# A change to a kernel

A Trainium2 kernel in raw Bass. Each change is traced through the code before it is run; then its result is given, and at the end why.

## The inputs

From the reference program:

~~~python
kernel_name = 'mk_adaln_ffn_d2_seqx_r8_7aae25'
~~~

The reference program's inputs, by name, type and shape:

~~~text
x: float32 [32, 32, 512]
condB_codebook: float32 [32]
itok_B_0_23: int32 [32]
L0_cond_weight: float32 [512, 512]
L0_cond_scale_log: float32 [512, 4, 1]
L0_cond_lora_A: float32 [64, 512]
L0_cond_lora_B: float32 [512, 64]
L0_ffn_weight_q4: int32 [8192, 16]
L0_ffn_weight_scale: float32 [8192, 1]
L0_ffn_bias: float32 [512]
L1_cond_W: float32 [512, 512]
L1_cond_b: float32 [512]
L1_cond_lora_As: float32 [32, 512, 16]
L1_cond_lora_Bs: float32 [32, 16, 512]
L1_ffn_W_gate: float16 [1792, 512]
L1_ffn_W_up: float16 [1792, 512]
L1_ffn_W_down: float16 [512, 1792]
~~~

## The kernel

This version passes the check below. Parts that the changes do not touch are left out, as marked.

~~~python
from contextlib import ExitStack
import concourse.bass as bass
from concourse import mybir
F32 = mybir.dt.float32
F32R = mybir.dt.float32r
F16 = mybir.dt.float16
BF16 = mybir.dt.bfloat16
I32 = mybir.dt.int32
ALU = mybir.AluOpType
ACT = mybir.ActivationFunctionType
AX_X = mybir.AxisListType.X
P = 128
T = 1024
D = 512
KT = D // P
NH = 2
N = T // NH
CODES = 32
CG = 4
RANK0 = 64
LORA0 = 32.0 / 64.0
GRP = 32
WARM_START = 5
WARM_MORE = 2
TINY = 1e-8
LIMIT = 3.4028234663852886e38
BEYOND = 64.0
R1 = 16
LORA1 = 32.0 / 16.0
SLOTS = 32
B = 32
TB = T // B
GB = P // R1
NG = B // GB
TG = GB * TB
M = 1792
MT = M // P
LAST_SLOT = 2
C_ID = 0
C_TRI = C_ID + P
C_IOTA = C_TRI + CODES
C_OWN = C_IOTA + CODES
C_BM = C_OWN + CODES
C_N = C_BM + TG
FIXED = 5
LOW, HIGH = slice(0, 2), slice(2, 4)
RING_LOW = ((0, LOW), (1, LOW), (0, HIGH), (1, HIGH), (0, LOW))
MORE_LOW, MORE_HIGH = (1, LOW), (0, HIGH)
RING_HIGH = ((1, HIGH), (0, LOW), (1, LOW), (0, HIGH), (1, HIGH))
MORE_MAX = CODES - 1 - FIXED
def build_program(nc, a, out):
    ctx = ExitStack()
    with ctx:
        def sb(name, shape, dt, stack=ctx):
            return stack.enter_context(nc.sbuf_tensor(name, shape, dt))
        def sem(name):
            return ctx.enter_context(nc.semaphore(name))
        con = sb("con", [P, C_N], F32)
        ones = sb("ones", [CODES, P], F32)
        codes_in = sb("codes_in", [1, CODES + 1], F32)
# ... lines 61 to 85 left out
        bias0 = sb("bias0", [P, KT], F32)
        bias1 = sb("bias1", [P, KT], F32)
        slot = sb("slot", [P, NG + 1], I32)
        slots = sb("slots", [1, B], I32)
        spare = sb("spare", [CODES, 2], F32)
        row16 = sb("row16", [P, NG], I32)
        row = sb("row", [P, NG], I32)
        x = sb("x", [P, KT, T], F32)
        wg_raw = sb("wg_raw", [P, KT, M], F16)
        wu_raw = sb("wu_raw", [P, KT, M], F16)
        w1_hi = sb("w1_hi", [P, KT, D], F32R)
        w1_lo = sb("w1_lo", [P, KT, D], F32R)
        ad_m = sb("ad_m", [P, 2 * TG], F32)
        ad_mhi = sb("ad_mhi", [P, 2 * TG], F32R)
        ad_mlo = sb("ad_mlo", [P, 2 * TG], F32R)
        def zone(name, size, *uses):
            got = []
            for use in uses:
                with ExitStack() as part:
                    got.append([sb(n, s, d, part) for n, s, d in use])
            sb(name, [P, size], F32)
            return got
        (w2t_hi, w2t_lo), (bd_hi, bd_lo) = zone(
            "zone_w2t", 2 * KT * D,
            [("w2t_hi", [P, KT - 1, D], F32R), ("w2t_lo", [P, KT - 1, D], F32R)],
            [("bd_hi", [P, NG, D], F32R), ("bd_lo", [P, NG, D], F32R)])
        (above,), (w01_hi, w01_lo), (ad_hi, ad_lo) = zone(
            "zone_above", 2 * KT * D,
            [("above", [P, 2, KT, D], F32R)],
            [("w01_hi", [P, KT, D], F32R), ("w01_lo", [P, KT, D], F32R)],
            [("ad_hi", [P, KT, D], F32R), ("ad_lo", [P, KT, D], F32R)])
        (w0, q, w2t, dsb), (w01,), (wc_hi, wc_lo, wd_raw), (gu_w, d_w) = zone(
            "zone_l0", 4 * KT * D,
            [("w0", [P, KT, D], F32), ("q", [P, KT, D], F32), ("w2t", [P, KT, D], F32), ("dsb", [P, KT, D], F32)],
            [("w01", [P, KT, D], F32)],
            [("wc_hi", [P, KT, D], F32R), ("wc_lo", [P, KT, D], F32R), ("wd_raw", [P, MT, D], F16)],
            [("gu_w", [P, 2, 2, KT, P], F32R), ("d_w", [P, 3, D], F32R)])
        (lora, idle, _, q4, s2, lev), (x_hi, x_lo), (c_hi, c_lo) = zone(
            "zone_x", 2 * KT * T,
            [("lora", [P, 2 * D], F32), ("idle", [P, N], BF16),
             ("beside_x_hi", [P, KT * T - 2 * D - N // 2], F32),
             ("q4", [P, 2, D], I32), ("s2", [P, 2, D], F32), ("lev", [P, KT, D], I32)],
            [("x_hi", [P, KT, T], F32R), ("x_lo", [P, KT, T], F32R)],
            [("c_hi", [P, KT, T], F32R), ("c_lo", [P, KT, T], F32R)])
        ((w1_raw, ad_raw, bd_raw), (x1_hi, x1_lo), (h, h_hi, h_lo, gact)) = zone(
            "zone_x1", 2 * KT * T,
            [("w1_raw", [P, KT, D], F32), ("ad_raw", [P, B, KT * R1], F32), ("bd_raw", [P, NG, D], F32)],
            [("x1_hi", [P, KT, T], F32R), ("x1_lo", [P, KT, T], F32R)],
            [("h", [P, 2, N], F32), ("h_hi", [P, 3, N], F32R), ("h_lo", [P, 3, N], F32R),
             ("gact", [P, 2, N], F32)])
        bank = [ctx.enter_context(nc.psum_tensor(f"bank{i}", [P, N], F32)) for i in range(8)]
        acc, delta, wc = bank[0:4], bank[4:8], bank[4:8]
        codes_in_ready, con_in, slog_in, lora_in, q4_in, s2_in = (sem(n) for n in (
            "codes_in_ready", "con_in", "slog_in", "lora_in", "q4_in", "s2_in"))
        w0_in = [sem(f"w0_in{i}") for i in range(KT)]
        x_in = [sem(f"x_in{i}") for i in range(KT)]
        w1_in, slot_in, bias_in, gate_up_in, down_in = (sem(n) for n in (
            "w1_in", "slot_in", "bias_in", "gate_up_in", "down_in"))
        ad_in, ad_late_in, slots_in, mask_in = sem("ad_in"), sem("ad_late_in"), sem("slots_in"), sem("mask_in")
        bd_in = [sem(f"bd_in{i}") for i in range(NG)]
        stored = sem("stored")
        names = ("tiny", "ones_set", "idle_set", "codes_made", "code_read", "sum_done", "last_done", "scale_made",
                 "rscale_made", "code0_made", "base_made", "delta_made", "dsb_made", "q_sum", "q_made", "first_scaled", "above_first", "above_low", "above_high",
                 "diag_made", "diag_act", "diag_first", "lora_padded", "low_used", "high_used", "place_made", "jump_made",
                 "levels", "w2t_made", "coded_made", "quant", "w01_hi_made", "w01_lo_made", "w2t_hi_made",
                 "w2t_lo_made", "row_made", "x_hi_made", "x_lo_made", "w1_hi_made", "w1_lo_made", "bd_hi_made",
                 "bd_lo_made", "ad_hi_made", "ad_lo_made", "wc_done", "wc_hi_made", "wc_lo_made", "x1_done",
                 "x1_made", "x1_hi_made", "x1_lo_made", "low_done", "ad_m_made", "ad_mhi_made", "ad_mlo_made",
                 "c_done", "c_hi_made", "c_lo_made", "gu_w_made", "d_w_made", "gate_done", "up_done",
                 "gact_made", "h_made", "h_hi_made", "h_lo_made", "down_done", "out_made", "jump_read",
                 "jump_hi_made", "jump_lo_made", "more_made", "rank_made", "more_low", "more_high")
        s = {n: sem(n) for n in names}
        block = ctx.enter_context(nc.Block())
        @block.sync
        def _(sp):
            sp.dma_start(codes_in[0:1, 0:CODES], a["codebook"]).then_inc(codes_in_ready, 16)
            sp.dma_start(lora[0:RANK0, :], a["lora"]).then_inc(lora_in, 16)
            for t in range(KT):
                sp.dma_start(w0[:, t, :], a["w0"][t]).then_inc(w0_in[t], 16)
            sp.dma_start(q4[:, :, :], a["q4"].rearrange("(w p) n -> p w n", p=P)).then_inc(q4_in, 16)
            for w in range(2):
                src = a["s2"][w * 8:(w + 1) * 8, :].unsqueeze(1).to_broadcast([8, 16, D])
                sp.dma_start(s2[:, w, :], src).then_inc(s2_in, 16)
            sp.dma_start(slots[:, :], a["slots"]).then_inc(slots_in, 16)
# ... lines 170 to 172 left out
            sp.dma_start(slot[:, :], a["slot"]).then_inc(slot_in, 16)
            sp.dma_start(con[:, C_BM:C_N], a["con"][:, C_BM:C_N]).then_inc(mask_in, 16)
            sp.dma_start(bias0[:, :], a["bias0"]).then_inc(bias_in, 16)
            sp.dma_start(bias1[:, :], a["bias1"]).then_inc(bias_in, 16)
            sp.wait_ge(slots_in, 16)
            for b in range(B // 2):
                slot_of = sp.value_load(slots[0:1, b:b + 1], min_val=0, max_val=SLOTS - 1)
                sp.dma_start(ad_raw[:, b, :], a["lora1_a"][bass.ds(slot_of, 1), :, :].rearrange("o p n -> (o p) n")
                             ).then_inc(ad_in, 16)
            sp.dma_start(wg_raw[:, :, :], a["wg"].rearrange("(k p) m -> p k m", p=P)).then_inc(gate_up_in, 16)
            sp.dma_start(wu_raw[:, :, :], a["wu"].rearrange("(k p) m -> p k m", p=P)).then_inc(gate_up_in, 16)
            sp.wait_ge(s["wc_done"], KT)
            sp.dma_start(wd_raw[:, :, :], a["wd"].rearrange("(t p) n -> p t n", p=P)).then_inc(down_in, 16)
            for m in range(KT):
# ... lines 187 to 193 left out
        def _(pool):
            pool.memset(lora[RANK0:P, :], 0.0).then_inc(s["lora_padded"], 1)
            pool.wait_ge(s["lora_padded"], 1)
            def first_of_loop(i, src, col):
                pool.tensor_scalar(diag[:, i, :], con[:, C_ID:C_ID + P], src[:, col:col + 1], None, ALU.mult
                                   ).then_inc(s["diag_made"], 1)
# ... lines 200 to 211 left out
            pool.wait_ge(slot_in, 16)
            pool.tensor_scalar(row16[:, :], slot[:, 0:NG], float(R1), 0.0, ALU.mult, ALU.add).then_inc(s["row_made"], 1)
            pool.wait_ge(s["row_made"], 1)
            pool.tensor_tensor(row[:, :], row16[:, :], slot[:, NG:NG + 1].to_broadcast([P, NG]), ALU.add
                               ).then_inc(s["row_made"], 1)
            pool.wait_ge(s["row_made"], 2)
            for g in range(NG):
                pool.indirect_dma_start(bd_raw[:, g, :], None, a["lora1_b"],
                                        bass.IndirectOffsetOnAxis(ap=row[:, g:g + 1], axis=0)).then_inc(bd_in[g], 16)
        @block.scalar
        def _(act):
            act.dma_start(slog[:, :], a["slog"]).then_inc(slog_in, 16)
            act.dma_start(con[:, 0:C_BM], a["con"][:, 0:C_BM]).then_inc(con_in, 16)
            act.wait_ge(s["ones_set"], 1)
            act.activation(spare[:, 0:1], ones[:, 0:1], ACT.Exp)
            act.wait_ge(slog_in, 16)
            act.activation(scale[:, :], slog[:, :], ACT.Exp).then_inc(s["scale_made"], 1)
            def diagonal_part(i, col):
                src, at = (jump, col + CODES) if i == 0 else (jump_lo, col)
                act.activation(diag[:, i, :], con[:, C_ID:C_ID + P], ACT.Copy,
                               scale=src[:, bass.ds(at, 1)]).then_inc(s["diag_made"], 1)
            def diagonal(e):
                act.wait_ge(s["high_used"], e - 3)
                diagonal_part(0, e)
                diagonal_part(1, e)
            def fixed_part(e, i, src, col):
                act.activation(diag_fixed[:, e, i, :], con[:, C_ID:C_ID + P], ACT.Copy, scale=src[:, col:col + 1]
                               ).then_inc(s["diag_act"], 1)
            def first_part(i, src, col):
                act.activation(diag_fixed[:, 0, i, :], con[:, C_ID:C_ID + P], ACT.Copy, scale=src[:, col:col + 1]
                               ).then_inc(s["diag_first"], 1)
            def lora_scaled(t):
                act.wait_ge(s["q_sum"], t + 1)
                act.activation(dsb[:, t, :], delta[t][:, :], ACT.Copy, scale=LORA0).then_inc(s["dsb_made"], 1)
            def first_scaled(g):
                at = slice(g * P, (g + 1) * P)
                return act.activation(q[:, 0, at], q[:, 0, at], ACT.Copy, scale=rscale[:, g:g + 1])
            def by_scale(t):
                act.wait_ge(s["q_sum"], t + 1)
                for g in range(CG):
                    at = slice(g * P, (g + 1) * P)
                    ins = act.activation(q[:, t, at], q[:, t, at], ACT.Copy, scale=rscale[:, t * CG + g:t * CG + g + 1])
                ins.then_inc(s["q_made"], 1)
            act.wait_ge(s["scale_made"], 1)
            act.wait_ge(s["code0_made"], 1)
            act.activation(base0[:, :], scale[:, :], ACT.Copy, scale=code0[:, 0:1]).then_inc(s["base_made"], 1)
            act.wait_ge(s["rscale_made"], 1)
            act.wait_ge(s["q_sum"], 1)
# ... lines 260 to 263 left out
            steps = slice(CODES, 2 * CODES)
            act.activation(jump_hi[:, :], bank[1][:, steps], ACT.Copy, scale=rpeak[:, 0:1]).then_inc(s["jump_hi_made"], 1)
            act.activation(jump[:, steps], bank[1][:, steps], ACT.Copy, scale=rpeak[:, 0:1]).then_inc(s["jump_read"], 1)
            act.activation(jump[:, 0:CODES], bank[1][:, 0:CODES], ACT.Copy, scale=rhalf[:, 0:1]
                           ).then_inc(s["jump_read"], 1)
# ... lines 269 to 285 left out
            def w2t_high(t):
                act.wait_ge(s["w2t_made"], t + 1)
                act.activation(w2t_hi[:, t - 1, :], w2t[:, t, :], ACT.Copy).then_inc(s["w2t_hi_made"], 1)
            def coded(t):
                if t < 2:
                    act.wait_ge(s["more_low"], more + 1)
                else:
                    act.wait_ge(s["high_used"], more + (2 + FIXED))
                for g in range(CG):
                    at, col = slice(g * P, (g + 1) * P), slice(t * CG + g, t * CG + g + 1)
                    ins = act.activation(w01[:, t, at], acc[t][:, at], ACT.Identity, bias=base0[:, col],
                                         scale=scale[:, col])
                ins.then_inc(s["coded_made"], 1)
            def w01_high(t):
                act.wait_ge(s["quant"], t + 1)
                act.activation(w01_hi[:, t, :], w01[:, t, :], ACT.Copy).then_inc(s["w01_hi_made"], 1)
            def x_high(n, k):
                act.wait_ge(x_in[k], 16)
                act.activation(x_hi[:, k, n * N:(n + 1) * N], x[:, k, n * N:(n + 1) * N], ACT.Copy
                               ).then_inc(s["x_hi_made"], 1)
            def w1_high(k):
                act.activation(w1_hi[:, k, :], w1_raw[:, k, :], ACT.Copy).then_inc(s["w1_hi_made"], 1)
            act.wait_ge(s["base_made"], 1)
            coded(0)
# ... lines 310 to 321 left out
            for k in range(KT):
                act.wait_ge(s["wc_done"], k + 1)
                act.wait_ge(s["w01_lo_made"], KT - 1)
                act.activation(wc_hi[:, k, :], wc[k][:, :], ACT.Copy, scale=2.0 / 15.0).then_inc(s["wc_hi_made"], 1)
            for k in range(KT):
                x_high(1, k)
            act.wait_ge(w1_in, 16)
            for k in range(KT):
                w1_high(k)
            for k in range(KT):
                if k == 0:
                    act.wait_ge(ad_in, 16 * (B // 2))
                    act.wait_ge(ad_late_in, 16 * (B // 2))
                act.activation(ad_hi[:, k, :].rearrange("p (b r) -> p b r", r=R1), ad_raw[:, :, k * R1:(k + 1) * R1],
                               ACT.Copy).then_inc(s["ad_hi_made"], 1)
            for g in range(NG):
                act.wait_ge(bd_in[g], 16)
                act.activation(bd_hi[:, g, :], bd_raw[:, g, :], ACT.Copy).then_inc(s["bd_hi_made"], 1)
            act.activation(spare[:, 1:2], ones[:, 0:1], ACT.Silu)
            act.wait_ge(s["w1_lo_made"], KT)
            act.wait_ge(s["ad_lo_made"], KT)
            act.wait_ge(s["bd_lo_made"], NG)
            def x1_high(i):
                n, m = i // KT, i % KT
                act.wait_ge(s["x1_made"], i + 1)
                act.activation(x1_hi[:, m, n * N:(n + 1) * N], x[:, m, n * N:(n + 1) * N], ACT.Copy
                               ).then_inc(s["x1_hi_made"], 1)
            def low_high(n):
                act.wait_ge(s["ad_m_made"], n + 1)
                if n:
                    act.wait_ge(s["c_done"], KT)
                act.activation(ad_mhi[:, :], ad_m[:, :], ACT.Copy).then_inc(s["ad_mhi_made"], 1)
            def c_high(i):
                n, m = i // KT, i % KT
                act.wait_ge(s["c_done"], i + 1)
                act.activation(c_hi[:, m, n * N:(n + 1) * N], bank[KT * n + m][:, :], ACT.Identity,
                               bias=bias1[:, m:m + 1]).then_inc(s["c_hi_made"], 1)
            for i in range(NH * KT):
                x1_high(i)
            low_high(0)
            act.wait_ge(bias_in, 32)
            for m in range(KT):
                c_high(m)
            low_high(1)
            act.wait_ge(gate_up_in, 32)
            def gate_weights(u, parity, col, first=False):
                if not first:
                    act.wait_ge(s["gate_done"], u - 1)
                act.activation(gu_w[:, parity, 0, :, :], wg_raw[:, :, bass.ds(col, P)], ACT.Copy
                               ).then_inc(s["gu_w_made"], 1)
            def up_weights(u, parity, col, first=False):
                if not first:
                    act.wait_ge(s["up_done"], u - 1)
                act.activation(gu_w[:, parity, 1, :, :], wu_raw[:, :, bass.ds(col, P)], ACT.Copy
                               ).then_inc(s["gu_w_made"], 1)
            for u in range(2):
                gate_weights(u, u, u * P, True)
                up_weights(u, u, u * P, True)
            for m in range(KT, 2 * KT):
                c_high(m)
            def hidden_last(u, parity):
                act.wait_ge(s["gate_done"], u + 1)
                act.wait_ge(s["h_made"], u - 1)
                act.activation(gact[:, parity, :], bank[2 * parity][:, :], ACT.Silu).then_inc(s["gact_made"], 1)
                act.wait_ge(s["h_made"], u + 1)
                act.activation(h_hi[:, LAST_SLOT, :], h[:, parity, :], ACT.Copy).then_inc(s["h_hi_made"], 1)
            def hidden(u, col2, parity, more=True):
                act.wait_ge(s["gate_done"], u + 1)
                if not (isinstance(u, int) and u < 2):
                    act.wait_ge(s["h_made"], u - 1)
                act.activation(gact[:, parity, :], bank[2 * parity][:, :], ACT.Silu).then_inc(s["gact_made"], 1)
# ... lines 393 to 395 left out
                if not (isinstance(u, int) and u < 2):
                    act.wait_ge(s["down_done"], u - 1)
                act.activation(h_hi[:, parity, :], h[:, parity, :], ACT.Copy).then_inc(s["h_hi_made"], 1)
                if more:
                    up_weights(u + 2, parity, col2)
            act.wait_ge(s["c_done"], 2 * KT)
            for n in range(NH):
                base = n * MT
# ... lines 404 to 414 left out
        def _(dve):
            steps = [0]
            def mark(ins):
                steps[0] += 1
                ins.then_inc(s["tiny"], 1)
                return steps[0]
            def after(number):
                dve.wait_ge(s["tiny"], number)
            def link(ins):
                after(mark(ins))
# ... lines 425 to 450 left out
            while d:
# ... lines 452 to 456 left out
                elif d == CODES // 16:
                    after(rpeak_made)
                    dve.tensor_scalar(code0[:, :], halved[:, 0:1], rpeak[:, 0:1], None, ALU.mult).then_inc(s["code0_made"], 1)
                else:
                    dve.wait_ge(s["scale_made"], 1)
# ... lines 462 to 467 left out
                d //= 2
            def diagonal_sum(col, i, src, mask):
                return dve.scalar_tensor_tensor(out=pick[:, i, :], in0=src[0:CODES, :], scalar=1.0,
                                                in1=con[0:CODES, mask:mask + CODES], op0=ALU.mult, op1=ALU.mult,
                                                accum_out=col[:, :])
# ... lines 473 to 487 left out
            def add_lora(t):
                dve.wait_ge(w0_in[t], 16)
                dve.wait_ge(s["delta_made"], t + 1)
                dve.scalar_tensor_tensor(out=q[:, t, :], in0=delta[t][:, :], scalar=LORA0, in1=w0[:, t, :],
                                         op0=ALU.mult, op1=ALU.add).then_inc(s["q_sum"], 1)
            def levels(high):
                w = lev[:, high:KT:2, :]
                if high:
                    dve.tensor_scalar(w, q4[:, :, :], 4, 15, ALU.logical_shift_right, ALU.bitwise_and
                                      ).then_inc(s["levels"], 1)
                else:
                    dve.tensor_scalar(w, q4[:, :, :], 15, None, ALU.bitwise_and).then_inc(s["levels"], 1)
            def compare_first(t):
                parity, place_of = RING_LOW[0]
                dve.tensor_scalar(above[:, parity, place_of.start + t, :], q[:, t, :], jump[:, 0:1], None, ALU.is_gt
                                  ).then_inc(s["above_first"], 1)
            def compare_low(e):
                parity, place_of = RING_LOW[e]
                if e >= 4:
                    dve.wait_ge(s["low_used"], e - 3)
                dve.tensor_scalar(above[:, parity, place_of, :], q[:, LOW, :], jump[:, e:e + 1], None, ALU.is_gt
                                  ).then_inc(s["above_low"], 1)
            def compare_high(e):
                parity, place_of = RING_HIGH[e]
                if e == 0:
                    dve.wait_ge(s["low_used"], 4)
                elif e == 1:
                    dve.wait_ge(s["low_used"], 5)
                elif e == 2:
                    dve.wait_ge(s["more_low"], more + 1)
                else:
                    dve.wait_ge(s["high_used"], more + (e - 1))
                dve.tensor_scalar(above[:, parity, place_of, :], q[:, HIGH, :], jump[:, e:e + 1], None, ALU.is_gt
                                  ).then_inc(s["above_high"], 1)
            def compare_more(e):
# ... lines 523 to 530 left out
                for i in range(2):
                    dve.wait_ge(s["q_made"], i + 1)
                    dve.tensor_scalar(above[:, parity, place_of.start + i, :], q[:, 2 + i, :], jump[:, bass.ds(e, 1)],
                                      None, ALU.is_gt).then_inc(s["more_high"], 1)
            def scaled(t):
                tile = q[:, t, :].rearrange("p (g n) -> p g n", g=CG)
                dve.wait_ge(s["q_sum"], t + 1)
                return mark(dve.tensor_tensor(
                    tile, tile, rscale[:, t * CG:(t + 1) * CG].unsqueeze(2).to_broadcast([P, CG, P]), ALU.mult))
# ... lines 540 to 547 left out
            def dequantised(t):
                dve.scalar_tensor_tensor(out=w2t[:, t, :], in0=lev[:, t, :], scalar=-7.5, in1=s2[:, t // 2, :],
                                         op0=ALU.add, op1=ALU.mult).then_inc(s["w2t_made"], 1)
            def w2t_low(t):
                dve.wait_ge(s["w2t_hi_made"], t)
                dve.tensor_tensor(w2t_lo[:, t - 1, :], w2t[:, t, :], w2t_hi[:, t - 1, :].bitcast(F32), ALU.subtract
                                  ).then_inc(s["w2t_lo_made"], 1)
            dve.wait_ge(s["jump_read"], 2)
            after(second_scaled)
# ... lines 557 to 569 left out
            def w01_low(t):
                dve.wait_ge(s["w01_hi_made"], t)
                dve.tensor_tensor(w01_lo[:, t, :], w01[:, t, :], w01_hi[:, t, :].bitcast(F32), ALU.subtract
                                  ).then_inc(s["w01_lo_made"], 1)
            def with_lora(t):
                dve.wait_ge(s["coded_made"], t + 1)
                dve.wait_ge(s["dsb_made"], t + 1)
                dve.tensor_tensor(w01[:, t, :], w01[:, t, :], dsb[:, t, :], ALU.add).then_inc(s["quant"], 1)
            def x_low(n, k):
                at = slice(n * N, (n + 1) * N)
                dve.wait_ge(s["x_hi_made"], n * KT + k + 1)
                dve.tensor_tensor(x_lo[:, k, at], x[:, k, at], x_hi[:, k, at].bitcast(F32), ALU.subtract
                                  ).then_inc(s["x_lo_made"], 1)
            compare_high(0)
            dve.wait_ge(q4_in, 16)
# ... lines 585 to 610 left out
            for k in range(KT):
                dve.wait_ge(s["wc_hi_made"], k + 1)
                if k == 0:
                    dve.wait_ge(s["quant"], KT)
                dve.scalar_tensor_tensor(out=wc_lo[:, k, :], in0=wc[k][:, :], scalar=2.0 / 15.0,
                                         in1=wc_hi[:, k, :].bitcast(F32), op0=ALU.mult, op1=ALU.subtract
                                         ).then_inc(s["wc_lo_made"], 1)
            for k in range(KT):
                x_low(1, k)
            for k in range(KT):
                dve.wait_ge(s["w1_hi_made"], k + 1)
                dve.tensor_tensor(w1_lo[:, k, :], w1_raw[:, k, :], w1_hi[:, k, :].bitcast(F32), ALU.subtract
                                  ).then_inc(s["w1_lo_made"], 1)
            for k in range(KT):
                dve.wait_ge(s["ad_hi_made"], k + 1)
                dve.tensor_tensor(ad_lo[:, k, :].rearrange("p (b r) -> p b r", r=R1), ad_raw[:, :, k * R1:(k + 1) * R1],
                                  ad_hi[:, k, :].bitcast(F32).rearrange("p (b r) -> p b r", r=R1), ALU.subtract
                                  ).then_inc(s["ad_lo_made"], 1)
            for g in range(NG):
                dve.wait_ge(s["bd_hi_made"], g + 1)
                dve.tensor_tensor(bd_lo[:, g, :], bd_raw[:, g, :], bd_hi[:, g, :].bitcast(F32), ALU.subtract
                                  ).then_inc(s["bd_lo_made"], 1)
            def x1_sum(i):
                n, m = i // KT, i % KT
                at = x[:, m, n * N:(n + 1) * N]
                dve.wait_ge(s["x1_done"], i + 1)
                dve.scalar_tensor_tensor(out=at, in0=bank[KT * n + m][:, :], scalar=bias0[:, m:m + 1], in1=at,
                                         op0=ALU.add, op1=ALU.add).then_inc(s["x1_made"], 1)
            def x1_low(i):
                n, m = i // KT, i % KT
                dve.wait_ge(s["x1_hi_made"], i + 1)
                dve.tensor_tensor(x1_lo[:, m, n * N:(n + 1) * N], x[:, m, n * N:(n + 1) * N],
                                  x1_hi[:, m, n * N:(n + 1) * N].bitcast(F32), ALU.subtract).then_inc(s["x1_lo_made"], 1)
            def low_mask(n):
                dve.wait_ge(mask_in, 16)
                dve.wait_ge(s["low_done"], n + 1)
                if n:
                    dve.wait_ge(s["ad_mlo_made"], 1)
                mask = con[:, C_BM:C_BM + TG].unsqueeze(1).to_broadcast([P, 2, TG])
                dve.tensor_tensor(ad_m[:, :].rearrange("p (g t) -> p g t", g=2),
                                  bank[KT * n + 3][:, :].rearrange("p (g t) -> p g t", g=2), mask, ALU.mult
                                  ).then_inc(s["ad_m_made"], 1)
                dve.wait_ge(s["ad_mhi_made"], n + 1)
                dve.tensor_tensor(ad_mlo[:, :], ad_m[:, :], ad_mhi[:, :].bitcast(F32), ALU.subtract
                                  ).then_inc(s["ad_mlo_made"], 1)
            def c_low(i):
                n, m = i // KT, i % KT
                dve.wait_ge(s["c_hi_made"], i + 1)
                dve.scalar_tensor_tensor(out=c_lo[:, m, n * N:(n + 1) * N], in0=bank[KT * n + m][:, :],
                                         scalar=bias1[:, m:m + 1], in1=c_hi[:, m, n * N:(n + 1) * N].bitcast(F32),
                                         op0=ALU.add, op1=ALU.subtract).then_inc(s["c_lo_made"], 1)
            dve.wait_ge(bias_in, 32)
            for n in range(NH):
                for i in range(n * KT, (n + 1) * KT):
                    x1_sum(i)
                    if i % KT:
                        x1_low(i - 1)
# ... lines 668 to 672 left out
            def down_weights(u, parity, t):
                if not (isinstance(u, int) and u < 2):
                    dve.wait_ge(s["down_done"], u - 1)
                dve.tensor_copy(d_w[:, parity, :].unsqueeze(1), wd_raw[:, bass.ds(t, 1), :]).then_inc(s["d_w_made"], 1)
            for m in range(KT, 2 * KT):
                c_low(m)
            dve.wait_ge(down_in, 16)
            dve.wait_ge(s["c_done"], 2 * KT)
            def hidden(u, t, parity):
                dve.wait_ge(s["gact_made"], u + 1)
                dve.wait_ge(s["up_done"], u + 1)
                if not (isinstance(u, int) and u < 2):
                    dve.wait_ge(s["h_lo_made"], u - 1)
                dve.tensor_tensor(h[:, parity, :], gact[:, parity, :], bank[2 * parity + 1][:, :], ALU.mult
                                  ).then_inc(s["h_made"], 1)
                down_weights(u, parity, t)
                dve.wait_ge(s["h_hi_made"], u + 1)
                dve.tensor_tensor(h_lo[:, parity, :], h[:, parity, :], h_hi[:, parity, :].bitcast(F32), ALU.subtract
                                  ).then_inc(s["h_lo_made"], 1)
            def hidden_last(u, t, parity):
                dve.tensor_copy(d_w[:, LAST_SLOT, :].unsqueeze(1), wd_raw[:, bass.ds(t, 1), :]).then_inc(s["d_w_made"], 1)
                dve.wait_ge(s["gact_made"], u + 1)
                dve.wait_ge(s["up_done"], u + 1)
                dve.wait_ge(s["h_lo_made"], u - 1)
                dve.tensor_tensor(h[:, parity, :], gact[:, parity, :], bank[2 * parity + 1][:, :], ALU.mult
                                  ).then_inc(s["h_made"], 1)
                dve.wait_ge(s["h_hi_made"], u + 1)
                dve.tensor_tensor(h_lo[:, LAST_SLOT, :], h[:, parity, :], h_hi[:, LAST_SLOT, :].bitcast(F32), ALU.subtract
                                  ).then_inc(s["h_lo_made"], 1)
            def out_sum_last():
                for m in range(KT):
                    dve.wait_ge(s["last_done"], m + 1)
                    dve.tensor_tensor(x[:, m, N:T], bank[KT + m][:, :], x[:, m, N:T], ALU.add).then_inc(s["out_made"], 1)
            def out_sum(n):
                for m in range(KT):
                    at = x[:, m, n * N:(n + 1) * N]
                    if m < KT - 1:
                        dve.wait_ge(s["sum_done"], (KT - 1) * n + m + 1)
                    else:
                        dve.wait_ge(s["down_done"], (n + 1) * MT)
                    dve.tensor_tensor(at, bank[KT + m][:, :], at, ALU.add).then_inc(s["out_made"], 1)
# ... lines 714 to 727 left out
        def _(pe):
            def keep_warm(count):
                one = nc.const_aps.tensor(1.0, [P, N], BF16)
                for _ in range(count):
                    pe.matmul(bank[0][:, :], one[:, 0:P], one[:, :], start=True, stop=True)
# ... lines 733 to 738 left out
            keep_warm(WARM_MORE)
            pe.matmul(bank[0][:, :], idle[:, 0:P], idle[:, :], start=True, stop=True).then_inc(s["more_low"], 1)
            pe.wait_ge(s["code_read"], 1)
            for i in range(2):
                pe.matmul(acc[2 + i][:, :], idle[:, 0:P], idle[:, :], start=True, stop=False, skip_group_check=True
                          ).then_inc(s["high_used"], 1)
            def lora_product(t):
                pe.matmul(delta[t][:, :], lora[:, D + t * P:D + (t + 1) * P], lora[:, 0:D], start=True, stop=True
                          ).then_inc(s["delta_made"], 1)
# ... lines 748 to 756 left out
            def add_first(t):
                pe.wait_ge(s["above_first"], 2 - t)
                parity, place_of = RING_LOW[0]
                for part in range(2):
                    pe.wait_ge(s["diag_first"], part + 1)
                    mm = pe.matmul(acc[t][:, :], diag_fixed[:, 0, part, :], above[:, parity, place_of.start + t, :],
                                   start=(part == 0), stop=False, skip_group_check=True)
                return mm
            def add_fixed(e, tiles, ring, used):
                for part in range(2):
                    if e == 0:
                        pe.wait_ge(s["diag_first"], part + 1)
                    else:
                        pe.wait_ge(s["diag_act"], 2 * (e - 1) + part + 1)
                    parity, place_of = ring[e]
                    for i, t in enumerate(tiles):
                        mm = pe.matmul(acc[t][:, :], diag_fixed[:, e, part, :], above[:, parity, place_of.start + i, :],
                                       start=False, stop=False, skip_group_check=True)
                mm.then_inc(s[used], 1)
            def add_part(t, where):
                parity, place_of = where
                for part in range(2):
                    mm = pe.matmul(acc[t][:, :], diag[:, part, :], above[:, parity, place_of.start + t % 2, :],
                                   start=False, stop=False, skip_group_check=True)
                return mm
            def add_more(e):
                pe.wait_ge(s["diag_made"], 2 * e - 8)
                pe.wait_ge(s["above_low"], e)
                add_part(0, MORE_LOW)
                add_part(1, MORE_LOW).then_inc(s["more_low"], 1)
                pe.wait_ge(s["more_high"], 2 * e - 9)
                add_part(2, MORE_HIGH)
                pe.wait_ge(s["more_high"], 2 * e - 8)
                add_part(3, MORE_HIGH).then_inc(s["high_used"], 1)
# ... lines 791 to 801 left out
            for e in range(FIXED):
                pe.wait_ge(s["above_high"], e + 1)
                add_fixed(e, (2, 3), RING_HIGH, "high_used")
            def three(dst, w_hi, w_lo, v_hi, v_lo, start, stop):
                pe.matmul(dst, w_hi, v_hi, start=start, stop=False)
                pe.matmul(dst, w_hi, v_lo, start=False, stop=False)
                return pe.matmul(dst, w_lo, v_hi, start=False, stop=stop)
            for t in range(KT):
# ... lines 810 to 813 left out
                else:
                    pe.wait_ge(s["w2t_lo_made"], t)
                    pe.wait_ge(s["w01_lo_made"], t)
                for k in range(KT):
                    at = slice(k * P, (k + 1) * P)
                    if t == 0:
                        pe.matmul(wc[k][:, :], w01[:, 0, at], w2t[:, 0, :], start=True, stop=False)
                    else:
                        mm = three(wc[k][:, :], w01_hi[:, t, at], w01_lo[:, t, at],
                                   w2t_hi[:, t - 1, :], w2t_lo[:, t - 1, :], False, t == KT - 1)
                    if t == KT - 1:
                        mm.then_inc(s["wc_done"], 1)
            for k in range(KT):
                pe.wait_ge(s["wc_hi_made"], k + 1)
                pe.wait_ge(s["wc_lo_made"], k + 1)
                pe.wait_ge(s["x_lo_made"], k + 1)
                for m in range(KT):
                    mm = three(bank[m][:, :], wc_hi[:, k, m * P:(m + 1) * P], wc_lo[:, k, m * P:(m + 1) * P],
                               x_hi[:, k, 0:N], x_lo[:, k, 0:N], k == 0, k == KT - 1)
                    if k == KT - 1:
                        mm.then_inc(s["x1_done"], 1)
            for m in range(KT):
                for k in range(KT):
                    pe.wait_ge(s["x_lo_made"], KT + k + 1)
                    mm = three(bank[KT + m][:, :], wc_hi[:, k, m * P:(m + 1) * P], wc_lo[:, k, m * P:(m + 1) * P],
                               x_hi[:, k, N:T], x_lo[:, k, N:T], k == 0, k == KT - 1)
                mm.then_inc(s["x1_done"], 1)
            for n in range(NH):
                pe.wait_ge(s["x1_lo_made"], (n + 1) * KT)
                for gg in range(2):
                    g = 2 * n + gg
                    for k in range(KT):
                        mm = three(bank[KT * n + 3][:, gg * TG:(gg + 1) * TG], ad_hi[:, k, g * P:(g + 1) * P],
                                   ad_lo[:, k, g * P:(g + 1) * P], x1_hi[:, k, g * TG:(g + 1) * TG],
                                   x1_lo[:, k, g * TG:(g + 1) * TG], k == 0, k == KT - 1)
                mm.then_inc(s["low_done"], 1)
                for m in range(KT):
                    if m == KT - 1:
                        pe.wait_ge(s["ad_m_made"], n + 1)
                    for k in range(KT):
                        three(bank[KT * n + m][:, :], w1_hi[:, k, m * P:(m + 1) * P], w1_lo[:, k, m * P:(m + 1) * P],
                              x1_hi[:, k, n * N:(n + 1) * N], x1_lo[:, k, n * N:(n + 1) * N], k == 0, False)
                    pe.wait_ge(s["ad_mlo_made"], n + 1)
                    for gg in range(2):
                        g = 2 * n + gg
                        mm = three(bank[KT * n + m][:, gg * TG:(gg + 1) * TG], bd_hi[:, g, m * P:(m + 1) * P],
                                   bd_lo[:, g, m * P:(m + 1) * P], ad_mhi[:, gg * TG:(gg + 1) * TG],
                                   ad_mlo[:, gg * TG:(gg + 1) * TG], False, gg == 1)
                    mm.then_inc(s["c_done"], 1)
            def gate_up(u, parity, n):
                tok = slice(n * N, (n + 1) * N)
                for part in range(2):
                    pe.wait_ge(s["gu_w_made"], 2 * u + part + 1)
                    if not (isinstance(u, int) and u < 2):
                        if part == 0:
                            pe.wait_ge(s["h_made"], u - 1)
                    for k in range(KT):
                        w = gu_w[:, parity, part, k, :]
                        pe.matmul(bank[2 * parity + part][:, :], w, c_hi[:, k, tok], start=(k == 0), stop=False)
                        mm = pe.matmul(bank[2 * parity + part][:, :], w, c_lo[:, k, tok], start=False,
                                       stop=(k == KT - 1))
                    mm.then_inc(s["up_done" if part else "gate_done"], 1)
            def down_part(m, slot):
                w = d_w[:, slot, m * P:(m + 1) * P]
                pe.matmul(bank[KT + m][:, :], w, h_hi[:, slot, :], start=False, stop=False, skip_group_check=True)
                return pe.matmul(bank[KT + m][:, :], w, h_lo[:, slot, :], start=False, stop=(slot == LAST_SLOT),
                                 skip_group_check=True)
            def down_last(u):
                for number in (u, u + 1):
                    pe.wait_ge(s["d_w_made"], number)
                    pe.wait_ge(s["h_hi_made"], number)
                    pe.wait_ge(s["h_lo_made"], number)
                    if number == u:
                        down_part(0, 0)
                        down_part(1, 0)
                for m in range(KT):
                    if m >= 2:
                        down_part(m, 0)
                    down_part(m, LAST_SLOT).then_inc(s["last_done"], 1)
            def down(u, parity, first=False, last=False):
                pe.wait_ge(s["d_w_made"], u + 1)
                pe.wait_ge(s["h_hi_made"], u + 1)
                pe.wait_ge(s["h_lo_made"], u + 1)
                for m in range(KT):
# ... lines 898 to 902 left out
                    if last and m < KT - 1:
                        mm.then_inc(s["sum_done"], 1)
                mm.then_inc(s["down_done"], 1)
            for n in range(NH):
                base = n * MT
# ... lines 908 to 911 left out
                if n:
                    pe.wait_ge(s["out_made"], KT)
                else:
                    pe.wait_ge(s["c_lo_made"], 2 * KT)
                down(base, 0, first=True)
                with pe.Fori(1, MT // 2 - n) as i:
                    gate_up(base + 2 * i, 0, n)
                    down(base + 2 * i - 1, 1)
                    gate_up(base + 2 * i + 1, 1, n)
                    down(base + 2 * i, 0)
                if n == 0:
                    gate_up(base + MT, 0, n + 1)
                    down(base + MT - 1, 1, last=True)
                else:
                    gate_up(base + MT - 2, 0, n)
                    gate_up(base + MT - 1, 1, n)
                    down(base + MT - 3, 1)
                    down_last(base + MT - 1)
def host_constants(np):
    con = np.zeros((P, C_N), np.float32)
    con[:, C_ID:C_ID + P] = np.eye(P)
    rows, toks = np.arange(P)[:, None], np.arange(TG)[None, :]
    con[:, C_BM:C_BM + TG] = np.where(rows // R1 == toks // TB, LORA1, 0.0)
    tri = np.tril(np.ones((CODES, CODES - 1)))
    con[:CODES, C_TRI:C_TRI + CODES - 1] = tri
    con[:CODES, C_OWN:C_OWN + CODES - 1] = tri - BEYOND * np.eye(CODES, CODES - 1)
    con[:CODES, C_OWN + CODES - 1] = BEYOND
    con[:, C_IOTA:C_IOTA + CODES] = np.arange(1, CODES + 1)
    return con
def kernel(**inputs):
    import numpy as np
    import concourse.bacc as bacc
    from concourse import mybir as mb
    from concourse.bass_utils import run_bass_kernel_spmd as run
    v = {k: np.asarray(x) for k, x in inputs.items()}
    arrays = {
        "codebook": v["condB_codebook"].reshape(1, CODES),
        "slog": v["L0_cond_scale_log"].reshape(2, P, 2, CG).transpose(1, 0, 2, 3).reshape(P, KT * CG),
        "lora": np.concatenate([v["L0_cond_lora_A"], v["L0_cond_lora_B"].reshape(2, P, 2, RANK0).transpose(
            3, 0, 2, 1).reshape(RANK0, D)], axis=1),
        "con": host_constants(np),
        "w0": v["L0_cond_weight"].reshape(2, P, 2, D).transpose(0, 2, 1, 3).reshape(KT, P, D),
        "slot": np.concatenate([np.repeat(v["itok_B_0_23"], R1).reshape(NG, P).T,
                                (np.arange(P, dtype=np.int32) % R1)[:, None]], axis=1),
        "q4": v["L0_ffn_weight_q4"].reshape(D, D // 2).T,
        "s2": v["L0_ffn_weight_scale"].reshape(D, D // GRP).T,
# ... lines 958 to 970 left out
    aps = {k: nc.dram_tensor("in_" + k, x.shape, mb.dt.from_np(x.dtype), kind="ExternalInput").ap()
           for k, x in arrays.items()}
    out = nc.dram_tensor("out_t", (D, T), mb.dt.float32, kind="ExternalOutput").ap()
# ... lines 974 to 977 left out
~~~

## The check

Each version is built for the chip and then run in the instruction-level simulator with its race detector on. The run must end, and the outputs must be finite and agree with the reference within bounds. A version can fail by a data race, a semaphore race, a deadlock, NaN or inf, wrong values, a read of memory that it has not written, or a refusal by the build. The simulator fills memory that was never written with NaN and refuses most reads of bytes that still belong to an earlier tile. The race detector takes semaphore waits and drains, with what follows from them, as order. Queue order serves between TensorE's matmuls and transposes, except in the row-tile case below; on another engine it does not order a compute instruction's write after an earlier compute instruction's read, whatever the distance. It also counts as data races, when nothing orders them, two engines on one PSUM bank and 32-partition quadrant, reads included; two matmuls from different row tiles of one tiling mode into one bank and quadrant; and two Pool instructions in which different Q7 cores both read or both write the same 16 partitions, the cores being counted from each operand's start partition. A wait on an engine's compute instruction covers its earlier compute instructions. Most reads of SBUF or PSUM bytes last written under another tensor's name are refused, padding included.

## Change 1, to the kernel above

~~~diff
--- before.py
+++ after.py
@@ -33,15 +33,19 @@
 GB = P // R1
 NG = B // GB
 TG = GB * TB
+HB = GB // 2
+HR = HB * R1
+HT = HB * TB
 M = 1792
 MT = M // P
 LAST_SLOT = 2
+HALVES = (((1, 0), False), ((3, 2), False), ((0, 1), True), ((2, 3), True))
 C_ID = 0
 C_TRI = C_ID + P
 C_IOTA = C_TRI + CODES
 C_OWN = C_IOTA + CODES
 C_BM = C_OWN + CODES
-C_N = C_BM + TG
+C_N = C_BM + HT
 FIXED = 5
 LOW, HIGH = slice(0, 2), slice(2, 4)
 RING_LOW = ((0, LOW), (1, LOW), (0, HIGH), (1, HIGH), (0, LOW))
@@ -95,9 +99,7 @@
         wu_raw = sb("wu_raw", [P, KT, M], F16)
         w1_hi = sb("w1_hi", [P, KT, D], F32R)
         w1_lo = sb("w1_lo", [P, KT, D], F32R)
-        ad_m = sb("ad_m", [P, 2 * TG], F32)
-        ad_mhi = sb("ad_mhi", [P, 2 * TG], F32R)
-        ad_mlo = sb("ad_mlo", [P, 2 * TG], F32R)
+        ad_m = sb("ad_m", [P, 2 * HT], F32)
         def zone(name, size, *uses):
             got = []
             for use in uses:
@@ -105,15 +107,15 @@
                     got.append([sb(n, s, d, part) for n, s, d in use])
             sb(name, [P, size], F32)
             return got
-        (w2t_hi, w2t_lo), (bd_hi, bd_lo) = zone(
+        (w2t_hi, w2t_lo), (bd,) = zone(
             "zone_w2t", 2 * KT * D,
             [("w2t_hi", [P, KT - 1, D], F32R), ("w2t_lo", [P, KT - 1, D], F32R)],
-            [("bd_hi", [P, NG, D], F32R), ("bd_lo", [P, NG, D], F32R)])
-        (above,), (w01_hi, w01_lo), (ad_hi, ad_lo) = zone(
+            [("bd", [P, NG, D], F32)])
+        (above,), (w01_hi, w01_lo), (ad,) = zone(
             "zone_above", 2 * KT * D,
             [("above", [P, 2, KT, D], F32R)],
             [("w01_hi", [P, KT, D], F32R), ("w01_lo", [P, KT, D], F32R)],
-            [("ad_hi", [P, KT, D], F32R), ("ad_lo", [P, KT, D], F32R)])
+            [("ad", [P, KT, D], F32)])
         (w0, q, w2t, dsb), (w01,), (wc_hi, wc_lo, wd_raw), (gu_w, d_w) = zone(
             "zone_l0", 4 * KT * D,
             [("w0", [P, KT, D], F32), ("q", [P, KT, D], F32), ("w2t", [P, KT, D], F32), ("dsb", [P, KT, D], F32)],
@@ -148,9 +150,9 @@
                  "rscale_made", "code0_made", "base_made", "delta_made", "dsb_made", "q_sum", "q_made", "first_scaled", "above_first", "above_low", "above_high",
                  "diag_made", "diag_act", "diag_first", "lora_padded", "low_used", "high_used", "place_made", "jump_made",
                  "levels", "w2t_made", "coded_made", "quant", "w01_hi_made", "w01_lo_made", "w2t_hi_made",
-                 "w2t_lo_made", "row_made", "x_hi_made", "x_lo_made", "w1_hi_made", "w1_lo_made", "bd_hi_made",
-                 "bd_lo_made", "ad_hi_made", "ad_lo_made", "wc_done", "wc_hi_made", "wc_lo_made", "x1_done",
-                 "x1_made", "x1_hi_made", "x1_lo_made", "low_done", "ad_m_made", "ad_mhi_made", "ad_mlo_made",
+                 "w2t_lo_made", "row_made", "x_hi_made", "x_lo_made", "w1_hi_made", "w1_lo_made", "bd_made",
+                 "ad_made", "wc_done", "wc_hi_made", "wc_lo_made", "x1_done",
+                 "x1_made", "x1_hi_made", "x1_lo_made", "low_done", "ad_m_made",
                  "c_done", "c_hi_made", "c_lo_made", "gu_w_made", "d_w_made", "gate_done", "up_done",
                  "gact_made", "h_made", "h_hi_made", "h_lo_made", "down_done", "out_made", "jump_read",
                  "jump_hi_made", "jump_lo_made", "more_made", "rank_made", "more_low", "more_high")
@@ -332,25 +334,20 @@
                 if k == 0:
                     act.wait_ge(ad_in, 16 * (B // 2))
                     act.wait_ge(ad_late_in, 16 * (B // 2))
-                act.activation(ad_hi[:, k, :].rearrange("p (b r) -> p b r", r=R1), ad_raw[:, :, k * R1:(k + 1) * R1],
-                               ACT.Copy).then_inc(s["ad_hi_made"], 1)
+                act.activation(ad[:, k, :].rearrange("p (b r) -> p b r", r=R1), ad_raw[:, :, k * R1:(k + 1) * R1],
+                               ACT.Copy).then_inc(s["ad_made"], 1)
             for g in range(NG):
                 act.wait_ge(bd_in[g], 16)
-                act.activation(bd_hi[:, g, :], bd_raw[:, g, :], ACT.Copy).then_inc(s["bd_hi_made"], 1)
+                act.activation(bd[:, g, :], bd_raw[:, g, :], ACT.Copy).then_inc(s["bd_made"], 1)
             act.activation(spare[:, 1:2], ones[:, 0:1], ACT.Silu)
             act.wait_ge(s["w1_lo_made"], KT)
-            act.wait_ge(s["ad_lo_made"], KT)
-            act.wait_ge(s["bd_lo_made"], NG)
+            act.wait_ge(s["ad_made"], KT)
+            act.wait_ge(s["bd_made"], NG)
             def x1_high(i):
                 n, m = i // KT, i % KT
                 act.wait_ge(s["x1_made"], i + 1)
                 act.activation(x1_hi[:, m, n * N:(n + 1) * N], x[:, m, n * N:(n + 1) * N], ACT.Copy
                                ).then_inc(s["x1_hi_made"], 1)
-            def low_high(n):
-                act.wait_ge(s["ad_m_made"], n + 1)
-                if n:
-                    act.wait_ge(s["c_done"], KT)
-                act.activation(ad_mhi[:, :], ad_m[:, :], ACT.Copy).then_inc(s["ad_mhi_made"], 1)
             def c_high(i):
                 n, m = i // KT, i % KT
                 act.wait_ge(s["c_done"], i + 1)
@@ -358,11 +355,9 @@
                                bias=bias1[:, m:m + 1]).then_inc(s["c_hi_made"], 1)
             for i in range(NH * KT):
                 x1_high(i)
-            low_high(0)
             act.wait_ge(bias_in, 32)
             for m in range(KT):
                 c_high(m)
-            low_high(1)
             act.wait_ge(gate_up_in, 32)
             def gate_weights(u, parity, col, first=False):
                 if not first:
@@ -621,15 +616,6 @@
                 dve.wait_ge(s["w1_hi_made"], k + 1)
                 dve.tensor_tensor(w1_lo[:, k, :], w1_raw[:, k, :], w1_hi[:, k, :].bitcast(F32), ALU.subtract
                                   ).then_inc(s["w1_lo_made"], 1)
-            for k in range(KT):
-                dve.wait_ge(s["ad_hi_made"], k + 1)
-                dve.tensor_tensor(ad_lo[:, k, :].rearrange("p (b r) -> p b r", r=R1), ad_raw[:, :, k * R1:(k + 1) * R1],
-                                  ad_hi[:, k, :].bitcast(F32).rearrange("p (b r) -> p b r", r=R1), ALU.subtract
-                                  ).then_inc(s["ad_lo_made"], 1)
-            for g in range(NG):
-                dve.wait_ge(s["bd_hi_made"], g + 1)
-                dve.tensor_tensor(bd_lo[:, g, :], bd_raw[:, g, :], bd_hi[:, g, :].bitcast(F32), ALU.subtract
-                                  ).then_inc(s["bd_lo_made"], 1)
             def x1_sum(i):
                 n, m = i // KT, i % KT
                 at = x[:, m, n * N:(n + 1) * N]
@@ -644,15 +630,10 @@
             def low_mask(n):
                 dve.wait_ge(mask_in, 16)
                 dve.wait_ge(s["low_done"], n + 1)
-                if n:
-                    dve.wait_ge(s["ad_mlo_made"], 1)
-                mask = con[:, C_BM:C_BM + TG].unsqueeze(1).to_broadcast([P, 2, TG])
+                mask = con[:, C_BM:C_BM + HT].unsqueeze(1).to_broadcast([P, 2, HT])
                 dve.tensor_tensor(ad_m[:, :].rearrange("p (g t) -> p g t", g=2),
-                                  bank[KT * n + 3][:, :].rearrange("p (g t) -> p g t", g=2), mask, ALU.mult
+                                  bank[KT * n + 3][:, 0:2 * HT].rearrange("p (g t) -> p g t", g=2), mask, ALU.mult
                                   ).then_inc(s["ad_m_made"], 1)
-                dve.wait_ge(s["ad_mhi_made"], n + 1)
-                dve.tensor_tensor(ad_mlo[:, :], ad_m[:, :], ad_mhi[:, :].bitcast(F32), ALU.subtract
-                                  ).then_inc(s["ad_mlo_made"], 1)
             def c_low(i):
                 n, m = i // KT, i % KT
                 dve.wait_ge(s["c_hi_made"], i + 1)
@@ -839,27 +820,35 @@
                                x_hi[:, k, N:T], x_lo[:, k, N:T], k == 0, k == KT - 1)
                 mm.then_inc(s["x1_done"], 1)
             for n in range(NH):
-                pe.wait_ge(s["x1_lo_made"], (n + 1) * KT)
+                pe.wait_ge(s["x1_made"], (n + 1) * KT)
+                pe.wait_ge(s["ad_made"], KT)
                 for gg in range(2):
                     g = 2 * n + gg
                     for k in range(KT):
-                        mm = three(bank[KT * n + 3][:, gg * TG:(gg + 1) * TG], ad_hi[:, k, g * P:(g + 1) * P],
-                                   ad_lo[:, k, g * P:(g + 1) * P], x1_hi[:, k, g * TG:(g + 1) * TG],
-                                   x1_lo[:, k, g * TG:(g + 1) * TG], k == 0, k == KT - 1)
+                        for h in range(2):
+                            rows, tok = slice(h * HR, (h + 1) * HR), n * N + gg * TG + h * HT
+                            mm = pe.matmul(bank[KT * n + 3][rows, gg * HT:(gg + 1) * HT],
+                                           ad[:, k, g * P + h * HR:g * P + (h + 1) * HR], x[:, k, tok:tok + HT],
+                                           start=(k == 0), stop=(k == KT - 1))
                 mm.then_inc(s["low_done"], 1)
+                pe.wait_ge(s["x1_lo_made"], (n + 1) * KT)
                 for m in range(KT):
                     if m == KT - 1:
                         pe.wait_ge(s["ad_m_made"], n + 1)
                     for k in range(KT):
                         three(bank[KT * n + m][:, :], w1_hi[:, k, m * P:(m + 1) * P], w1_lo[:, k, m * P:(m + 1) * P],
                               x1_hi[:, k, n * N:(n + 1) * N], x1_lo[:, k, n * N:(n + 1) * N], k == 0, False)
-                    pe.wait_ge(s["ad_mlo_made"], n + 1)
+                pe.wait_ge(s["bd_made"], NG)
+                for places, last in HALVES:
                     for gg in range(2):
                         g = 2 * n + gg
-                        mm = three(bank[KT * n + m][:, gg * TG:(gg + 1) * TG], bd_hi[:, g, m * P:(m + 1) * P],
-                                   bd_lo[:, g, m * P:(m + 1) * P], ad_mhi[:, gg * TG:(gg + 1) * TG],
-                                   ad_mlo[:, gg * TG:(gg + 1) * TG], False, gg == 1)
-                    mm.then_inc(s["c_done"], 1)
+                        for h in range(2):
+                            m, rows, tok = places[h], slice(h * HR, (h + 1) * HR), gg * TG + h * HT
+                            mm = pe.matmul(bank[KT * n + m][:, tok:tok + HT], bd[rows, g, m * P:(m + 1) * P],
+                                           ad_m[rows, gg * HT:(gg + 1) * HT], start=False, stop=last and gg == 1,
+                                           skip_group_check=True)
+                            if last and gg == 1:
+                                mm.then_inc(s["c_done"], 1)
             def gate_up(u, parity, n):
                 tok = slice(n * N, (n + 1) * N)
                 for part in range(2):
@@ -930,8 +919,8 @@
 def host_constants(np):
     con = np.zeros((P, C_N), np.float32)
     con[:, C_ID:C_ID + P] = np.eye(P)
-    rows, toks = np.arange(P)[:, None], np.arange(TG)[None, :]
-    con[:, C_BM:C_BM + TG] = np.where(rows // R1 == toks // TB, LORA1, 0.0)
+    rows, toks = np.arange(P)[:, None] % HR, np.arange(HT)[None, :]
+    con[:, C_BM:C_BM + HT] = np.where(rows // R1 == toks // TB, LORA1, 0.0)
     tri = np.tril(np.ones((CODES, CODES - 1)))
     con[:CODES, C_TRI:C_TRI + CODES - 1] = tri
     con[:CODES, C_OWN:C_OWN + CODES - 1] = tri - BEYOND * np.eye(CODES, CODES - 1)
~~~

### Trace

**Step 1. The hunks in order.**
- Constants: HB = 4, HR = 64, HT = 128; `HALVES` is added; `C_N` shrinks by 128 columns.
- SBUF: `ad_m` becomes [P, 256]; `ad_mhi` and `ad_mlo` go. `bd` and `ad` (F32) replace the hi/lo pairs in `zone_w2t` and `zone_above`.
- Semaphores: `bd_made` and `ad_made` replace four; `ad_mhi_made` and `ad_mlo_made` go.
- ACT: copies into `ad` and `bd`; `low_high` is removed; two waits change.
- DVE: the `ad_lo` and `bd_lo` loops go; `low_mask` reads columns 0:256 of bank 3 or 7.
- PE: the low product is plain F32 from `x`, in column halves. The second product uses row halves, in `HALVES` order, with new `c_done` places.
- Host: the mask is folded to 64 rows by 128 tokens.

**Step 2. Indices and mask.** GB = 8, TB = 32, TG = 256. For g=1, h=1, `ad` columns 192:256 are batches 12 to 15. Tokens start at 256+128 = 384 = 12*32, so they match. The mask compares `(p % 64)//16` with `toks//32`, both 0 to 3. The second product takes `bd[64:128, g]` with `ad_m[64:128, gg*128:...]` and writes columns `gg*256+128`. For n=1, gg=1, h=1: g=3, tokens 896:1024, columns 384:512. Arithmetic is right.

**Step 3. Names and space.** `h` is a loop variable inside `_(pe)`, which makes it local there. The printed PE helpers use `h_hi` and `h_lo`; DVE and ACT keep the outer tensor `h`. Space shrinks and the zones keep their sizes.

**Step 4. Bytes under `ad` and `bd`.** `ad` has 2048 floats at the start of its zone, over `w01_hi`. `bd` has 2048 floats over `w2t_hi` and the first 512 of `w2t_lo`. ACT writes both after its loop reached `act.wait_ge(s["wc_done"], k + 1)` with k=3, so PE has finished with the old tensors. The first PE read of `ad` follows `pe.wait_ge(s["ad_made"], KT)`, and that of `bd` follows `pe.wait_ge(s["bd_made"], NG)`.

**Step 5. Could x1 overwrite raw inputs too early, now that the `_lo_made` waits are gone?** The only readers of `ad_raw` and `bd_raw` are now on ACT. Queue order would not protect a write after those reads, but ACT waits for `ad_made` 4 and `bd_made` 4 before `x1_high`. DVE's `x1_lo` covers `bd_raw`, and it waits for `x1_hi_made`, which follows those waits. `w1_raw` keeps `act.wait_ge(s["w1_lo_made"], KT)`.

**Step 6. PE's early read of `x`.** n=0 waits for `x1_made` 4 and n=1 for 8, so the token half is summed and bank 3 or 7 has been read out by DVE. `w1_hi` and `w1_lo` are read only after `x1_lo_made`, which lies later on DVE than `w1_lo`, and that waited for `w1_hi_made`. Later writes of `x` are the output sums, behind PE's down products.

**Step 7. Low product in bank 3.** K = 128, M = 64, outputs on partitions 0:64 and 64:128. The Trainium skill on PSUM states that `start` clears bits per bank and written quadrants. So h=0 and h=1 do not clear each other, though interleaved. For gg=1, `start` clears the bits of the completed gg=0 group but keeps its data. Both halves use all 128 rows, so they are not different row tiles. `low_done` sits on the last matmul. Whether the group check keeps the two open groups apart by quadrant is not printed; the hardware rule permits them.

**Step 8. Reuse of `ad_m`.** The wait for `ad_mlo_made` is gone. Can `low_mask(1)` overwrite `ad_m` while PE reads it for n=0? It waits for `low_done` 2, raised by a PE matmul after every n=0 product. A wait on that instruction covers the earlier ones. DVE's read of bank 3 ends before PE's m=3 write through `ad_m_made`.

**Step 9. Second product: accumulation and counts.** The w1 products start all 512 columns of every bank, so the later `start=False` adds. Final increments fall in order m=0, 1, 2, 3: place (0,1) at gg=1 gives banks 0 and 1, place (2,3) gives 2 and 3. The four additions to each bank cover columns 0, 128, 256 and 384, each once. On completion order `c_done` = m+1 means bank m is finished, and 8 is the last instruction of n=1. The operands' row starts agree at 0 or 64.

**Step 10. Row tiles in one bank.** Each matmul has K = 64: h=0 is the row tile at 0, h=1 the one at 64, in one tiling mode. For n=0 the queue is:
- 1 to 4: bank 1 (row 0), bank 0 (row 64), bank 1 (row 0), bank 0 (row 64).
- 5 to 8: bank 3 (row 0), bank 2 (row 64), bank 3, bank 2.
- 9 to 12: bank 0 (row 0), bank 1 (row 64), bank 0, bank 1.
- 13 to 16: bank 2 (row 0), bank 3 (row 64), bank 2, bank 3.

Neighbours never share a bank. But number 4 writes bank 0, all four quadrants, from row 64, and number 9 writes bank 0 from row 0. What orders them? After `pe.wait_ge(s["bd_made"], NG)` there is no wait, drain or full-array matmul through number 16. Disjoint columns do not help, since the rule is by bank and quadrant. The same pair exists for banks 1 (3 and 10), 2 (8 and 13) and 3 (7 and 14), and again in banks 4 to 7.

**Step 11. Does the distance order them?** The Trainium skill on TensorE says matmuls start and end in program order. Four matmuls lie between 4 and 9, including two on each row tile, so overlap on silicon looks unlikely. Yet the PSUM page leaves synchronising different row tiles to software, and the check withholds queue order across row tiles, taking only waits and drains. On that reading the spacing lowers the probability of collision but creates no edge. A detector that also follows same-tile chains could accept it; that is the open point.

**Step 12. Weighing.** Values, the reuse of `ad_m`, the zones and the counts all close. The remaining fault is the unsynchronised pair of row tiles in bank 0, first met at number 9 of n=0 and independent of data. The forecast is a data race, with real doubt over whether the spacing in `HALVES` counts as order.

Verdict before the run: it fails with a data race (chance of passing: 42 in 100).

### Result

The version failed with a data race.

~~~text
PsumBankConflict: PSUM bank conflict (core 0): PE WRITE(bank0) and the earlier PE WRITE(bank0) both use PSUM bank 0, partitions 0-31, and nothing orders them: the earlier instruction is PE instruction #268 and engine PE is only synchronized with PE instructions through #216. PSUM collision: two Tensor Engine matmuls from different row tiles (stationary operands at SBUF partitions 64 and 0, tiling mode 64x128) write the same PSUM bank quadrant (partitions 0-127 and 0-127) without ordering. The PE array runs different row tiles of one tiling mode concurrently; on trn2 this is NRT error 1004 (PSUM_COLLISION) at 4 or more fp32 columns per matmul and silently wrong sums at 1-2 columns.
Prior Instruction I-1751 :  PE Matmult out=[dt.float32@bank0_set+384:[[512, 128], [1, 128]]] in=[dt.float32@ad_m_set+16512:[[256, 64], [1, 128]], dt.float32@bd_set+131584:[[2048, 64], [1, 128]]] start_tensor_calc=False stop_tensor_calc=False tile_size=(64, 128) tile_position=(64, 0) 
Current Instruction I-1756 :  PE Matmult out=[dt.float32@bank0_set:[[512, 128], [1, 128]]] in=[dt.float32@ad_m_set:[[256, 64], [1, 128]], dt.float32@bd_set:[[2048, 64], [1, 128]]] start_tensor_calc=False stop_tensor_calc=False tile_size=(64, 128) tile_position=(0, 0) 
~~~

## Trying a fix

Step 10 found this pair. Prior I-1751, PE instruction #268 at tile_position (64, 0) writing from column 384 of bank 0, is its number 4; current I-1756 at (0, 0) is its number 9. PE is synchronized only through #216, so the spacing in `HALVES` gives no order, and a completion wait must.

~~~diff
--- before.py
+++ after.py
@@ -153,5 +153,5 @@
                  "w2t_lo_made", "row_made", "x_hi_made", "x_lo_made", "w1_hi_made", "w1_lo_made", "bd_made",
                  "ad_made", "wc_done", "wc_hi_made", "wc_lo_made", "x1_done",
-                 "x1_made", "x1_hi_made", "x1_lo_made", "low_done", "ad_m_made",
+                 "x1_made", "x1_hi_made", "x1_lo_made", "low_done", "ad_m_made", "half_done",
                  "c_done", "c_hi_made", "c_lo_made", "gu_w_made", "d_w_made", "gate_done", "up_done",
                  "gact_made", "h_made", "h_hi_made", "h_lo_made", "down_done", "out_made", "jump_read",
@@ -841,4 +841,6 @@
                 pe.wait_ge(s["bd_made"], NG)
                 for places, last in HALVES:
+                    if last:
+                        pe.wait_ge(s["half_done"], 2 * (n + 1))
                     for gg in range(2):
                         g = 2 * n + gg
@@ -850,4 +852,6 @@
                             if last and gg == 1:
                                 mm.then_inc(s["c_done"], 1)
+                            elif gg == 1 and h == 1:
+                                mm.then_inc(s["half_done"], 1)
             def gate_up(u, parity, n):
                 tok = slice(n * N, (n + 1) * N)
~~~

`half_done` rises at numbers 4 and 8, so it reaches 2 for n=0 and 4 for n=1 before the swapped places start. The wait covers both row tiles of all four banks, and no increment it leaves uncounted can come before it. One semaphore is added where several were removed. What could still show is a hidden fault: `c_done` alternating between row tiles, or a bank read whose stop flags cover only some columns. A pass is likely. Chance of passing: 85 in 100.

The patched version stopped with an error in the simulator.

~~~text
RuntimeError: Attempt to read from psum tensor bank0 but that data is in the middle of an accumulation group. 
~~~

### A second try, on top of the first

The first fault is gone: no bank conflict is reported, and the new error is another fault that it hid. The message names a read of bank 0 with an accumulation group open, not the reader; likely it is `c_high(0)`, behind `c_done`. The w1 `three(..., k == 0, False)` calls open a tracked group over bank 0 and never stop it. The only stop is number 11, `stop=last and gg == 1`, and the change gave that matmul `skip_group_check=True`. Such matmuls appear to leave the tracking alone: those on `acc` start, never stop, and are read without complaint. So the stop closes nothing, in banks 0 to 7 alike. Before, a tracked stop over columns 256:512 closed the bank. Dropping the flag restores tracked stops in all eight banks, each on its bank's last matmul.

~~~diff
--- before.py
+++ after.py
@@ -848,6 +848,5 @@
                             m, rows, tok = places[h], slice(h * HR, (h + 1) * HR), gg * TG + h * HT
                             mm = pe.matmul(bank[KT * n + m][:, tok:tok + HT], bd[rows, g, m * P:(m + 1) * P],
-                                           ad_m[rows, gg * HT:(gg + 1) * HT], start=False, stop=last and gg == 1,
-                                           skip_group_check=True)
+                                           ad_m[rows, gg * HT:(gg + 1) * HT], start=False, stop=last and gg == 1)
                             if last and gg == 1:
                                 mm.then_inc(s["c_done"], 1)
~~~

Each of the four matmuls per bank now continues the open w1 group, and its last one, at gg=1 of a swapped place, stops it before `c_done` rises. The version before change 1 did the same with a stop over part of the columns, so a stop over 128 columns should close the bank too. The risk is a tracker that treats narrower columns or the 64-row tiles differently. Values and waits stay as they were, which makes a pass likely. Chance of passing: 77 in 100.

The patched version passed the check.

The pass confirms both repairs together: PE's completion wait on `half_done`, and a final stop that is tracked again. It does not show how the tracker treats skipped matmuls on `acc`, some of which lie in left-out lines, nor does the message name the reader; the patched version was not run on a chip. The wait cures the first fault. Dropping `skip_group_check=True` only satisfies the simulator's group check: it leaves operands, `start`, `stop` and waits as they were, and on trn2 the stop flag has no observable effect. It orders a little more than needed, since place `(0, 1)` also waits for number 8 where number 4 would do; that overlap is given up.

## Why change 1 failed

The rule that decides the first fault comes from the check and the message: queue order does not serve across row tiles of one tiling mode in one bank and quadrant. The Trainium skill's PSUM page likewise leaves ordering different row tiles of one bank to software. Before the change the second LoRA products contracted all 128 rows, so no two of them came from different row tiles and queue order was enough. The wait on `half_done` supplies real completion order.

The second fault has its own rule, given by the simulator's error: data in a PSUM tensor may not be read while that data is in the middle of a tracked accumulation group. The w1 products open that group, so the matmul that ends it must be tracked too. The runs bear this out, as removing `skip_group_check=True` was the only difference between the error and the pass.

On a chip, overlapping pairs give error 1004. Whether four intervening 128-column matmuls keep this pair apart is not settled and was not run.

The trace in hindsight. The forecast was right, and step 10 decided it. Step 11's open point is settled for the checker: neither the spacing nor same-tile chains were accepted as order. Step 7 left the group check open; this version ran in the simulator up to number 9, so the simulator accepted the interleaved halves of the low product for n=0. The trace did not ask whether the last matmul on each bank closed the group that w1 opened. Step 9 looked at `start=False` and the counts only, and step 12 took the row tiles for the one remaining fault, while the first try uncovered the open group. The matching row-tile pairs in banks 1 to 3 and 4 to 7 were not reported, as the run stopped at the first; the wait in the patched version covers them too.

To carry over. When matmuls are split into row tiles, list the writes of each PSUM bank and 32-partition quadrant by row tile and look for a completion wait or a drain between writes from different row tiles of one tiling mode. Disjoint columns and other matmuls in between are not an order. Then, for the simulator, check that a tracked group opened on a bank is stopped by a matmul that the group check still tracks before anything reads the bank.
